# A change to a kernel

A Trainium2 kernel in raw Bass. Each change is traced through the code before it is run; then its result is given, and at the end why.

## The inputs

The reference program's inputs, by name, type and shape:

~~~text
x: float32 [4, 256, 256]
ctx_2048: float32 [4, 256, 256]
L0_ffn_gate_w: float32 [64, 256]
L0_ffn_e_bias: float32 [64]
L0_ffn_gate_proj: float32 [64, 176, 256]
L0_ffn_up_proj: float32 [64, 176, 256]
L0_ffn_down_proj: float32 [64, 256, 176]
L0_ffn_shared_gate_w: float32 [352, 256]
L0_ffn_shared_up_w: float32 [352, 256]
L0_ffn_shared_down_w: float32 [256, 352]
~~~

## The kernel

This version passes the check below. Parts that the changes do not touch are left out, as marked.

~~~python
import concourse.bass as bass
from concourse import mybir
from contextlib import ExitStack
def xattn_moe_kernel(
    nc: bass.Bass,
    x: bass.AP,
    ctx_kn: bass.AP,
    gate_kn: bass.AP,
    e_bias: bass.AP,
    w_gu: bass.AP,
    w_down: bass.AP,
# ... lines 12 to 18 stand in the diff
    ALU = mybir.AluOpType
    ACT = mybir.ActivationFunctionType
    X = mybir.AxisListType.X
    P = 128
    T, H = x.shape
    BATCH = ctx_kn.shape[0]
    E = gate_kn.shape[1]
    I = w_down.shape[1]
    GU = 2 * I
    C = T // P
    CPB = C // BATCH
    HC = C // 2
# ... lines 31 to 37 stand in the diff
    SW = [min(P, IS - a) for a in range(0, IS, P)]
    NS = len(SW)
    TH = T // 2
    assert E & (E - 1) == 0
    assert I0 <= P and I % 2 == 0
    MAX_SLOTS = (T * TOPK + E * (P - 1)) // P
    R = 4
    LAST = 4
    CL = C // LAST
    BLOCK = 8
    QUADS = -(-MAX_SLOTS // R)
    AHEAD = R + 2
    COLS = max(R * QUADS + AHEAD, R * (QUADS + 1) + 3)
# ... lines 51 to 53 left out
    with ctx:
        def sb(name, shape, dt=fp32):
            return ctx.enter_context(nc.sbuf_tensor(name, shape, dt))
        def sem(name):
            return ctx.enter_context(nc.semaphore(name))
        ident = sb("ident", [P, P])
        ident_bf = sb("ident_bf", [P, P], bf16)
        ones_bf = sb("ones_bf", [P, P], bf16)
        tri_bf = sb("tri_bf", [P, P], bf16)
        trie_bf = sb("trie_bf", [E, 2, E], bf16)
        ones_f = sb("ones_f", [P, P])
        tie = sb("tie", [P, NGROUP, NGROUP])
# ... lines 66 to 72 stand in the diff
        gate_sb = sb("gate_sb", [P, KB, E])
        bias_sb = sb("bias_sb", [P, E])
# ... lines 75 to 82 left out
        early = sb("early", [P, 3 * C * H])
# ... lines 84 to 107 left out
        x1 = sb("x1", [P, C, H])
        xf = sb("xf", [P, C, H])
        xfT = sb("xfT", [P, KB, T])
        scores = sb("scores", [P, C, E])
# ... lines 112 to 117 left out
        gmask = sb("gmask", [P, C * NGROUP])
        masked = sb("masked", [P, C, E])
# ... lines 120 to 126 stand in the diff
        ntl = sb("ntl", [E, 1])
        ntl_bf = sb("ntl_bf", [E, P], bf16)
        nh_bf = sb("nh_bf", [E, 2], bf16)
        has = sb("has", [E, 1])
        base = sb("base", [P, E])
        cum_col = sb("cum_col", [E, 2])
        pos = sb("pos", [P, C, E])
# ... lines 134 to 136 left out
        posj_h = sb("posj_h", [P, C, 8], fp16)
        posp_h = sb("posp_h", [P, C, 8], fp16)
# ... lines 139 to 145 stand in the diff
        idx_tab = sb("idx_tab", [P, COLS], i32)
        slot_tab = sb("slot_tab", [1, 2], i32)
        nth_tab = sb("nth_tab", [1, COLS], i32)
        quad_tab = sb("quad_tab", [1, QUADS + 1, 2, R], i32)
        used_tab = sb("used_tab", [1, E + 1], i32)
        first_tab = sb("first_tab", [1, E + 1], i32)
        sizes = sb("sizes", [1, 2], i32)
        quads_f = sb("quads_f", [1, 2])
        last_used = sb("last_used", [1, 1])
        s_silu = early[:, 3 * C * H - 2 * TH:3 * C * H].rearrange("p (b t) -> p b t", b=2)
# ... lines 156 to 168 stand in the diff
        gu_lo = sb("gu_lo", [P, 2, KB * GU], fp32r)
        silu = early_t[:, 0:2 * I].rearrange("p (b i) -> p b i", b=2)
# ... lines 171 to 177 stand in the diff
        ld_c, ld_gate, ld_bias, ld_sh = (sem(n) for n in ("ld_c", "ld_gate", "ld_bias", "ld_sh"))
        cqs_ok, dqq_ok, qs_ok, qv_ok, cq2_ok = (sem(n) for n in ("cqs_ok", "dqq_ok", "qs_ok", "qv_ok", "cq2_ok"))
        made = sem("made")
        dve = sem("dve")
        ln_var, ln_std = sem("ln_var"), sem("ln_std")
        camax_ok, camaxT_ok, cmx_v, cmx_ok, cbc_ok = (sem(n) for n in ("camax_ok", "camaxT_ok", "cmx_v", "cmx_ok", "cbc_ok"))
        cv_ok, cm_ok, cq_ok, t_ok, tx_ok = (sem(n) for n in ("cv_ok", "cm_ok", "cq_ok", "t_ok", "tx_ok"))
        xq_ok, xqT_ps, xqT_ok, att_ps, att_used = (sem(n) for n in ("xq_ok", "xqT_ps", "xqT_ok", "att_ps", "att_used"))
        xf_ok, xfT_ps, xfT_ok, logit_ps, score_ok = (sem(n) for n in ("xf_ok", "xfT_ps", "xfT_ok", "logit_ps", "score_ok"))
        mask_ok, cnt_ps, ntl_ok, cum_ps = (sem(n) for n in ("mask_ok", "cnt_ps", "ntl_ok", "cum_ps"))
        ohs_ok, ohj_ok, ohp_ok = (sem(n) for n in ("ohs_ok", "ohj_ok", "ohp_ok"))
        tab_ps, ge_ok, slot_ps, regs_ok, tabs_ok = (sem(n) for n in ("tab_ps", "ge_ok", "slot_ps", "regs_ok", "tabs_ok"))
        rows_st, cw_ok, zero_ok = sem("rows_st"), sem("cw_ok"), sem("zero_ok")
        sh_fin_v = sem("sh_fin_v")
        sh_gu, sh_act, sh_up, sh_int, sh_out, sh_outc, sh_fin = (
            sem(n) for n in ("sh_gu", "sh_act", "sh_up", "sh_int", "sh_out", "sh_outc", "sh_fin"))
# ... lines 194 to 209 stand in the diff
            return dram[0:T, 0:(cols or dram.shape[1])].rearrange("(c p) h -> p c h", p=P)
        ATT_BUFFER = [0, 1, 2, 0, 1, 0, 1, 0]
# ... lines 212 to 218 stand in the diff
                    with eng.Fori(first, first + BLOCK, 2) as pair:
# ... lines 220 to 226 stand in the diff
            eng.dma_start(d_ring[:, r, :, :], w_down[bass.ds(e, 1), :, :].rearrange("a (s p) h -> p (a s) h", p=I0)).then_inc(d_in[r], 16)
        def quads_of(eng):
            return eng.value_load(sizes[0:1, 0:1], min_val=1, max_val=QUADS)
        SLOT_ROWS = [(0, COLS), (COLS, COLS), (2 * COLS, E + 1), (2 * COLS + E + 1, E + 1)]
        SHARED = ["u0", "u1", "u2", "d0", "u3", "d1", "u4", "d2", "u5", "d3", "d4", "d5", "d6", "d7"]
        ONE_HOTS_AT = {"u3": [0], "d1": [1, 2], "u4": [3, 4], "d2": [5, 6], "u5": [7]}
        def gather(pool, r):
            pool.wait_ge(rows_st, 48)
            pool.sem_inc(pool_go, 1)
            pool.indirect_dma_start(
                out=rows[:, r, :], out_offset=None, in_=xfw,
                in_offset=bass.IndirectOffsetOnAxis(ap=gidx[:, r:r + 1], axis=0),
                bounds_check=T + P - 1, oob_is_err=True).then_inc(row_in[r], 16)
        def add_chunk(pool, c):
            pool.wait_ge(sh_outc, c + 1)
            pool.tensor_tensor(fin[:, c, :], s_out[:, c % 2, :], x1[:, c, :], ALU.add).then_inc(sh_fin, 1)
        def vector_out(v, c):
            v.wait_ge(sh_out, c + 1)
            v.tensor_tensor(fin[:, c, :], OB[c % 2][:, 0:H], x1[:, c, :], ALU.add).then_inc(sh_fin_v, 1)
        def shared_out(act, c):
            act.wait_ge(sh_out, c + 1)
            if c >= 2:
                act.wait_ge(sh_fin, c - 1)
            act.activation(s_out[:, c % 2, :], OB[c % 2][:, 0:H], ACT.Copy).then_inc(sh_outc, 1)
        def rows_high(act, b):
            act.activation(r_hi[:, b, :, :], XT[b][:, 0:H].rearrange("p (k t) -> p k t", k=KB), ACT.Copy).then_inc(rhi_ok, 1)
        def number(eng, register):
            return eng.snap(register, min_val=0, max_val=E - 1)
        def four_registers(eng, name):
            return [eng.alloc_register(f"{name}{r}") for r in range(R)]
        def load_quad(eng, registers, quad, numbers_only=False):
            part = quad_tab[0:1, bass.ds(quad, 1), (1 if numbers_only else 0):2, :]
            eng.load(registers, part.rearrange("p q a r -> p (q a r)"))
        def weights_high(act, nth, b):
            act.activation(gu_hi[:, b:b + 1, :], gu_ring[:, bass.ds(nth % R, 1), :], ACT.Copy).then_inc(ghi_ok, 1)
        def weights_low(v, nth, b, count):
            v.wait_ge(ghi_ok, count)
            v.tensor_tensor(gu_lo[:, b:b + 1, :], gu_ring[:, bass.ds(nth % R, 1), :], gu_hi[:, b:b + 1, :].bitcast(fp32),
                            ALU.subtract).then_inc(glo_ok, 1)
        def rows_low(v, b, count):
# ... lines 267 to 274 stand in the diff
            v.tensor_tensor(inter[:, b, :], silu[:, b, :], GB[b][:, I:GU], ALU.mult).then_inc(inter_ok, 1)
        def shared_gate(act, u):
# ... lines 277 to 280 left out
            act.activation(s_silu[0:w, u % 2, :], bank[2 + 2 * (u % 2)][0:w, :], ACT.Silu).then_inc(sh_act, 1)
            act.activation(s_up[0:w, u % 2, :], bank[3 + 2 * (u % 2)][0:w, :], ACT.Copy).then_inc(sh_up, 1)
        @block.sync
        def _(sp):
            for h in range(2):
                sp.dma_start(x_sb[:, h * HC:(h + 1) * HC, :],
                             x[h * HC * P:(h + 1) * HC * P, :].rearrange("(c p) n -> p c n", p=P)).then_inc(ld_x[h], 16)
            sp.dma_start(c_sb[:, :, :], ctx_kn.rearrange("b (k p) n -> p (b k) n", p=P)).then_inc(ld_c, 16)
            sp.dma_start(gate_sb[:, :, :], gate_kn.rearrange("(k p) e -> p k e", p=P)).then_inc(ld_gate, 16)
            sp.dma_start(bias_sb[:, :], e_bias.partition_broadcast(P)).then_inc(ld_bias, 16)
            sp.dma_start(sgu_sb[:, :, :], ws_gu).then_inc(ld_sh, 16)
            full = IS // P * P
# ... lines 293 to 303 stand in the diff
            def first_slot(n):
                return sp.value_load(first_tab[0:1, bass.ds(n, 1)], min_val=1, max_val=MAX_SLOTS)
            def announce(loaded, place, loads, there):
                sp.wait_ge(loaded[place], loads * 16)
                sp.sem_inc(there, 1)
            experts = [used_expert(r) for r in range(3)]
            for r in range(3):
                load_gu(sp, experts[r], r)
            announce(gu_in, 0, 1, gu_there)
            experts.append(used_expert(3))
            load_down(sp, experts[0], 0)
            announce(gu_in, 1, 1, gu_there)
            load_gu(sp, experts[3], 3)
            load_down(sp, experts[1], 1)
            announce(gu_in, 2, 1, gu_there)
            announce(d_in, 0, 1, down_there)
            load_down(sp, experts[2], 2)
            announce(gu_in, 3, 1, gu_there)
# ... lines 322 to 329 stand in the diff
            sp.wait_ge(glo_ok, first)
            load_gu(sp, e, 0)
            with sp.Fori(0, E // R - 1) as i:
                with sp.If(i < rings):
                    e, first = used_expert(i * R + R), first_slot(i * R + 1)
                    for r in range(R):
                        e_next, first_next = used_expert(i * R + (R + r + 1)), first_slot(i * R + (r + 2))
                        sp.wait_ge(glo_ok, first_next)
                        load_gu(sp, e_next, (r + 1) % R)
                        announce(gu_in, r, i + 2, gu_there)
                        sp.wait_ge(out_ps, first)
                        load_down(sp, e, r)
                        announce(d_in, (r - 1) % R, i + (1 if r == 0 else 2), down_there)
# ... lines 343 to 348 stand in the diff
            def step(ins):
                steps[0] += 1
                ins.then_inc(made, 1)
            def cut(t, pattern, mult, op, fill):
                pool.affine_select(out=t, in_=t, compare_op=op, fill=fill, base=0, pattern=pattern,
                                   channel_multiplier=mult).then_inc(made, 1)
                steps[0] += 1
            step(pool.memset(ident[:, :], 0.0))
            step(pool.memset(ident_bf[:, :], 0.0))
            step(pool.memset(tri_bf[:, :], 1.0))
            step(pool.memset(trie_bf[:, :, :], 1.0))
# ... lines 360 to 366 stand in the diff
            cut(tri_bf[:, :], [[1, P]], -1, ALU.is_gt, 0.0)
            cut(trie_bf[:, :, :], [[-1, 2], [1, E]], -1, ALU.is_ge, 0.0)
            cut(tie[:, :, :], [[1, NGROUP], [-1, NGROUP]], 0, ALU.is_gt, 0.0)
            step(pool.iota(iota_row[:, :], pattern=[[1, COLS]], base=0, channel_multiplier=0,
                           allow_small_or_imprecise_dtypes=True))
            step(pool.iota(iota_k[:, :, :], pattern=[[1, COLS], [0, TOPK]], base=0, channel_multiplier=0,
                           allow_small_or_imprecise_dtypes=True))
            step(pool.iota(part_pad[:, :], pattern=[[0, 1]], base=T + 1, channel_multiplier=1,
# ... lines 375 to 384 stand in the diff
            pool.wait_ge(cq_ok, 1)
            pool.tensor_tensor(cq_flat[:, 0:HALF_C], cv[:, 0:HALF_C], cm[:, 0:HALF_C], ALU.subtract).then_inc(cq_ok, 1)
            for c in range(C):
                pool.wait_ge(t_ok, KB * (c + 1))
                pool.tensor_tensor(att[:, ATT_BUFFER[c], :], att[:, ATT_BUFFER[c], :], x_sb[:, c, :], ALU.add).then_inc(tx_ok, 1)
            for what in SHARED[:-HC]:
                n = int(what[1])
                if what[0] == "u":
# ... lines 393 to 395 left out
                    pool.tensor_tensor(s_int[0:w, n, :], s_silu[0:w, n % 2, :], s_up[0:w, n % 2, :], ALU.mult).then_inc(sh_int, 1)
                else:
                    add_chunk(pool, n)
# ... lines 399 to 432 stand in the diff
            act.activation(std[:, :], var_e[:, :], ACT.Sqrt).then_inc(ln_std, 1)
            act.wait_ge(cqs_ok, 1)
            act.wait_ge(ld_c, 16)
            for s in range(C * KB):
                a, n = s // KB, s % KB
                act.activation(cv[:, s * P:(s + 1) * P], c_sb[:, a, n * P:(n + 1) * P], ACT.Copy,
                               scale=cqs[:, s:s + 1]).then_inc(cv_ok, 1)
            act.wait_ge(qs_ok, 2)
            for s in range(C, C * KB):
                c, k = s // KB, s % KB
                act.activation(qv[:, s * P:(s + 1) * P], ln[:, c, k * P:(k + 1) * P], ACT.Copy,
                               scale=qs[:, s:s + 1]).then_inc(qv_ok, 1)
# ... lines 445 to 447 left out
            for h in range(2):
                act.wait_ge(xqT_ps, h + 1)
                act.activation(xqT[:, h * HC:(h + 1) * HC, :, :], bank[2 + h][:, :].bitcast(bf16).rearrange(
                    "p (c k t) -> p c k t", c=HC, k=KB), ACT.Copy).then_inc(xqT_ok, 1)
                act.wait_ge(dqq_ok, CPB)
                for c in range(h * HC, (h + 1) * HC):
# ... lines 454 to 457 left out
                    for n in range(KB):
                        act.activation(att[:, b, n * P:(n + 1) * P], bank[ATT_BANKS[b][0]][:, n * P:(n + 1) * P], ACT.Copy,
                                       scale=dqq[:, c, 0, n:n + 1]).then_inc(t_ok, 1)
                    if c == HC + 1:
                        second_root(0)
            for h in range(2):
                for b in range(h * HC // 2, (h + 1) * HC // 2):
                    act.wait_ge(xfT_ps, b + 1)
                    act.activation(xfT[:, :, 2 * b * P:(2 * b + 2) * P].rearrange("p k (c t) -> p c k t", t=P),
                                   bank[b % 2][:, :].rearrange("p (c k t) -> p c k t", c=2, k=KB), ACT.Copy).then_inc(xfT_ok, 1)
# ... lines 468 to 470 left out
                act.activation(scores[:, h * HC:(h + 1) * HC, :], bank[4 + h][:, 0:HC * E].rearrange(
                    "p (c e) -> p c e", c=HC), ACT.Sigmoid).then_inc(score_ok, 1)
            for what in SHARED[:-HC]:
                if what[0] == "u":
# ... lines 475 to 480 stand in the diff
                                   scale=token1[:, c:c + 1]).then_inc(ohj_ok, 1)
            act.wait_ge(regs_ok, 1)
            quads = quads_of(act)
# ... lines 484 to 486 left out
            for f in range(2):
                nth = number(act, first_nths[f])
# ... lines 489 to 494 left out
            act.activation(silu[:, 0, :], GB[0][:, 0:I], ACT.Silu).then_inc(silu_ok, 1)
# ... lines 496 to 502 stand in the diff
                                   ACT.Copy).then_inc(iT_ok, 1)
                    act.wait_ge(rT_ps, i * R + (r + 3))
                    rows_high(act, r % 2)
                    nth = number(act, nths[r])
                    if r == R - 1:
                        load_quad(act, nths, i + 1, numbers_only=True)
                    act.wait_ge(gu_there, (nth & (E - 1)) + 1)
# ... lines 510 to 518 stand in the diff
            made_by = [0]
            def step(ins):
                made_by[0] += 1
                ins.then_inc(dve, 1)
            def settle():
                v.wait_ge(dve, made_by[0])
            def norm_stats(src, c0, c1):
# ... lines 526 to 531 left out
                v.tensor_scalar(var_e[:, c0:c1], mv[:, c0:c1, 1], LN_EPS, None, ALU.add).then_inc(ln_var, 1)
# ... lines 533 to 551 left out
            def scales(src, floor, mul, div, to):
# ... lines 553 to 556 left out
                v.tensor_scalar(mul[:, :], mul[:, :], FP8_MAX, None, ALU.mult).then_inc(to, 1)
                v.tensor_scalar(div[:, :], div[:, :], 1.0 / FP8_MAX, None, ALU.mult).then_inc(to, 1)
# ... lines 559 to 566 left out
            v.tensor_scalar(var_e[:, :], mv[:, :, 1], LN_EPS, None, ALU.add).then_inc(ln_var, 1)
# ... lines 568 to 574 left out
            v.tensor_reduce(cmx[:, :], bank[0][0:16, 0:P], X, ALU.max).then_inc(cmx_v, 1)
            v.wait_ge(cmx_v, 1)
            v.tensor_scalar(cdiag[:, :], ident[0:16, 0:16], cmx[:, 0:1], None, ALU.mult).then_inc(cmx_ok, 1)
# ... lines 578 to 587 left out
            for h in range(CPB):
                v.tensor_tensor(
                    dqq[:, h::CPB, :, :], dq[:, :].rearrange("p (c k) -> p c k", k=KB)[:, h::CPB, :].unsqueeze(3)
                    .to_broadcast([P, BATCH, KB, KB]), cdq[:, :].rearrange("p (b k n) -> p b k n", b=BATCH, k=KB),
                    ALU.mult).then_inc(dqq_ok, 1)
# ... lines 593 to 613 left out
            def attend(c):
                v.wait_ge(att_ps, 2 * c + 2)
                v.wait_ge(tx_ok, c + 1)
                for n in range(KB):
                    cols = slice(n * P, (n + 1) * P)
                    ins = v.scalar_tensor_tensor(x1[:, c, cols], bank[ATT_BANKS[ATT_BUFFER[c]][1]][:, cols], dqq[:, c, 1, n:n + 1],
                                                 att[:, ATT_BUFFER[c], cols], ALU.mult, ALU.add)
                    if n == KB - 1:
                        ins.then_inc(att_used, 1)
# ... lines 623 to 631 left out
            for c in range(HC):
                normalise(xf, x1, c).then_inc(xf_ok, 1)
# ... lines 634 to 639 left out
            for c in range(HC, C):
                normalise(xf, x1, c).then_inc(xf_ok, 1)
            v.wait_ge(ld_bias, 16)
            for h in range(2):
# ... lines 644 to 666 left out
                step(v.tensor_tensor(masked[:, cs, :].rearrange("p c (g s) -> p (c g) s", s=GSZ),
                                     choice[:, cs, :].rearrange("p c (g s) -> p (c g) s", s=GSZ),
                                     gmask[:, gs].unsqueeze(2).to_broadcast([P, HC * NGROUP, GSZ]), ALU.mult))
# ... lines 670 to 674 left out
                    step(v.match_replace(replaced[:, c, :], top8[:, c, :], masked[:, c, :], -3.0e38))
# ... lines 676 to 682 stand in the diff
            step(v.tensor_scalar(ntl[:, :], cnt[:, :], ROUND, ROUND, ALU.add, ALU.subtract))
            settle()
            step(v.tensor_scalar(has[:, :], ntl[:, :], 1.0, None, ALU.min))
            step(v.tensor_copy(ntl_bf[:, :], ntl[:, 0:1].to_broadcast([E, P])))
            v.tensor_copy(nh_bf[:, 0:1], ntl[:, :]).then_inc(ntl_ok, 1)
# ... lines 688 to 694 stand in the diff
            step(v.reciprocal(winv[:, :], wsum[:, :]))
# ... lines 696 to 712 stand in the diff
                step(v.max(pos8[:, c, :], pos[:, c, :]))
            settle()
            step(v.tensor_scalar(posj[:, :, :], pos8[:, :, :], 1.0 / P, -1.0 / P - HALF, ALU.mult, ALU.add))
            settle()
            step(v.tensor_scalar(posj[:, :, :], posj[:, :, :], ROUND, ROUND, ALU.add, ALU.subtract))
            settle()
            step(v.tensor_copy(posj_h[:, :, :], posj[:, :, :]))
            step(v.tensor_scalar(posp[:, :, :], posj[:, :, :], -float(P), -1.0, ALU.mult, ALU.add))
# ... lines 721 to 723 left out
            def register_tables():
# ... lines 725 to 737 left out
                v.tensor_scalar(sizes[:, :], quads_f[:, :], ROUND, ROUND, ALU.add, ALU.subtract).then_inc(regs_ok, 1)
# ... lines 739 to 744 stand in the diff
                v.tensor_tensor(oh_p[:, c, :, :], posp_h[:, c, :].unsqueeze(1).to_broadcast([P, P, TOPK]),
                                iota_k[:, 0:P, :], ALU.is_equal).then_inc(ohp_ok, 1)
            quads = quads_of(v)
            experts, nths = four_registers(v, "v_expert"), four_registers(v, "v_nth")
            first_experts, first_nths = four_registers(v, "v_first_expert")[:2], four_registers(v, "v_first_nth")
            load_quad(v, experts + nths, 0)
            v.load(first_experts, slot_tab[0:1, :])
            v.load(first_nths, nth_tab[0:1, 0:R])
            v.wait_ge(tab_ps, 1)
            step(v.tensor_scalar(padv[:, :], bank[0][:, 0:COLS], 0.0, part_pad[:, 0:1], ALU.is_equal, ALU.mult))
            settle()
            v.scalar_tensor_tensor(idx_tab[:, :], bank[0][:, 0:COLS], -1.0, padv[:, :], ALU.add, ALU.add).then_inc(tabs_ok, 1)
            v.wait_ge(tabs_ok, 1)
            for r in range(R):
                v.tensor_copy(gidx[:, r:r + 1], idx_tab[:, r:r + 1]).then_inc(gidx_ok, 1)
            for c in range(HC, C):
                vector_out(v, c)
                if c < HC + 2:
                    weights_low(v, number(v, first_nths[c - HC]), c - HC, c - HC + 1)
# ... lines 764 to 788 stand in the diff
            pe.wait_ge(camax_ok, 1)
            pe.transpose(bank[0][0:16, 0:P], camax[:, :], ident[:, :]).then_inc(camaxT_ok, 1)
            pe.wait_ge(cmx_ok, 1)
            pe.matmul(bank[1][:, 0:16], ones_f[0:16, :], cdiag[:, :], start=True, stop=True).then_inc(cbc_ok, 1)
            for h in range(2):
                pe.wait_ge(xq_ok, h + 1)
                to = bank[2 + h][:, :].bitcast(bf16).rearrange("p (c k t) -> p c k t", c=HC, k=KB)
                for c in range(HC):
                    for k in range(KB):
                        ins = pe.transpose(to[:, c, k, :], xq[:, h * HC + c, k * P:(k + 1) * P], ident_bf[:, :])
                ins.then_inc(xqT_ps, 1)
# ... lines 800 to 810 left out
            def turn_normalised(h):
                for c in range(h * HC, (h + 1) * HC):
                    pe.wait_ge(xf_ok, c + 1)
                    for k in range(KB):
                        at = ((c % 2) * KB + k) * P
                        ins = pe.transpose(bank[(c // 2) % 2][:, at:at + P], xf[:, c, k * P:(k + 1) * P], ident[:, :])
                    if c % 2:
                        ins.then_inc(xfT_ps, 1)
            def logits(h):
                pe.wait_ge(ld_gate, 16)
                for c in range(h * HC, (h + 1) * HC):
                    pe.wait_ge(xfT_ok, c // 2 + 1)
                    at = (c - h * HC) * E
                    for k in range(KB):
                        ins = pe.matmul(bank[4 + h][:, at:at + E], xfT[:, k, c * P:(c + 1) * P], gate_sb[:, k, :],
                                        start=(k == 0), stop=(k == KB - 1))
                ins.then_inc(logit_ps, 1)
            def shared_gate_up(u):
# ... lines 829 to 834 left out
                for which in range(2):
                    for k in range(KB):
                        at = which * IS + s * P
                        ins = pe.matmul(bank[2 + which + 2 * (u % 2)][0:SW[s], :], sgu_sb[:, k, at:at + SW[s]],
                                        xfT[:, k, h * TH:(h + 1) * TH], start=(k == 0), stop=(k == KB - 1))
                ins.then_inc(sh_gu, 1)
            def shared_down(c):
                h, at = c // HC, (c % HC) * P
                pe.wait_ge(sh_int, NS * (h + 1))
                if c >= HC + 2:
                    pe.wait_ge(sh_fin_v, c - HC - 1)
                elif c >= 2:
                    pe.wait_ge(sh_outc, c - 1)
                for s in range(NS):
                    ins = pe.matmul(OB[c % 2][:, 0:H], s_int[0:SW[s], h * NS + s, at:at + P], sd_sb[0:SW[s], s, :],
                                    start=(s == 0), stop=(s == NS - 1))
                ins.then_inc(sh_out, 1)
            def counts():
# ... lines 853 to 857 left out
                for c in range(C):
                    ins = pe.matmul(bank[1][0:E, 0:1], mask_bf[:, c, :], ones_bf[:, 0:1], start=(c == 0), stop=(c == C - 1))
                ins.then_inc(cnt_ps, 1)
            def cumulate():
                pe.wait_ge(ntl_ok, 2)
                pe.matmul(bank[1][:, 0:2 * E], ntl_bf[:, :], trie_bf[:, :, :].rearrange("p a e -> p (a e)"), start=True, stop=True)
                pe.matmul(bank[1][0:E, 2 * E:2 * E + 2], trie_bf[:, 0, :], nh_bf[:, :], start=True, stop=True).then_inc(cum_ps, 1)
            def slot_experts():
                pe.wait_ge(ge_ok, 2)
                rows_of = ((ones_f[0:E, 0:1], slot_ge), (has[:, 0:1], slot_ge), (ones_f[0:E, 0:1], used_ge), (ntl[:, 0:1], used_ge))
# ... lines 868 to 874 stand in the diff
                        pe.wait_ge(ohj_ok, c + 1)
                        pe.wait_ge(ohp_ok, c + 1)
                    ins = pe.matmul(bank[0][:, 0:COLS], oh_p[:, c, :, n % 8], oh_j[:, c, :, n % 8], start=(n == 0), stop=(n == C * 8 - 1))
                ins.then_inc(tab_ps, 1)
            turn_normalised(0)
            logits(0)
            pe.wait_ge(ld_sh, 48)
# ... lines 882 to 888 stand in the diff
                    routing()
            def turn_rows(r, b):
                for k in range(KB):
                    ins = pe.transpose(XT[b][:, k * P:(k + 1) * P], rows[:, r, k * P:(k + 1) * P], ident[:, :])
                ins.then_inc(rT_ps, 1)
            def gate_up(b):
                parts = [(gu, r, k) for k in range(KB) for gu, r in ((gu_hi, r_hi), (gu_lo, r_hi), (gu_hi, r_lo))]
                for s, (gu, r, k) in enumerate(parts):
                    ins = pe.matmul(GB[b][:, 0:GU], r[:, b, k, :], gu[:, b, k * GU:(k + 1) * GU],
                                    start=(s == 0), stop=(s == len(parts) - 1))
                ins.then_inc(gu_ps, 1)
            pe.wait_ge(tabs_ok, 1)
            for f in range(2):
                pe.wait_ge(row_in[f], 16)
# ... lines 903 to 905 left out
            gate_up(0)
# ... lines 907 to 913 stand in the diff
                    turn_rows((r + 2) % R, b)
                    pe.wait_ge(inter_ok, i * R + (r + 1))
                    for s in range(2):
                        ins = pe.transpose(IT[b][0:I0, s * P:(s + 1) * P], inter[:, b, s * I0:(s + 1) * I0], ident[:, :])
                    ins.then_inc(iT_ps, 1)
                    pe.wait_ge(glo_ok, i * R + (r + 2))
                    pe.wait_ge(rT_ok, i * R + (r + 2))
                    gate_up((r + 1) % 2)
                    nth = number(pe, nths[r])
                    place = bass.ds(nth % R, 1)
                    pe.wait_ge(down_there, (nth & (E - 1)) + 1)
                    if r == R - 1:
                        pe.load(nths, nth_tab[0:1, bass.ds(i * R + R, R)])
                    pe.wait_ge(iT_ok, i * R + (r + 1))
                    for s in range(2):
                        ins = pe.matmul(OB[b][:, 0:H], iT[:, b, s, :], d_ring[:, place, s, :], start=(s == 0), stop=(s == 1))
                    ins.then_inc(out_ps, 1)
            loop_over_quads(pe, quads, quad)
def kernel(x, ctx_2048, L0_ffn_gate_w, L0_ffn_e_bias, L0_ffn_gate_proj, L0_ffn_up_proj, L0_ffn_down_proj,
# ... lines 933 to 949 left out
    host = {
        "x": xs.reshape(t, h),
        "ctx_kn": arr(ctx_2048).transpose(0, 2, 1),
        "gate_kn": gate_w.T,
# ... lines 954 to 957 left out
        "ws_down": arr(L0_ffn_shared_down_w).T,
    }
    host = {k: np.ascontiguousarray(v) for k, v in host.items()}
# ... lines 961 to 969 stand in the diff
~~~

## The check

Each version is built for the chip and then run in the instruction-level simulator with its race detector on. The run must end, and the outputs must be finite and agree with the reference within bounds. A version can fail by a data race, a semaphore race, a deadlock, NaN or inf, wrong values, a read of memory that it has not written, or a refusal by the build. The simulator fills memory that was never written with NaN and refuses most reads of bytes that still belong to an earlier tile. The race detector takes semaphore waits and drains, with what follows from them, as order. Queue order serves between TensorE's matmuls and transposes, except in the row-tile case below; on another engine it does not order a compute instruction's write after an earlier compute instruction's read, whatever the distance. It also counts as data races, when nothing orders them, two engines on one PSUM bank and 32-partition quadrant, reads included; two matmuls from different row tiles of one tiling mode into one bank and quadrant; and two Pool instructions in which different Q7 cores both read or both write the same 16 partitions, the cores being counted from each operand's start partition. A wait on an engine's compute instruction covers its earlier compute instructions. Most reads of SBUF or PSUM bytes last written under another tensor's name are refused, padding included.

## Change 1, to the kernel above

~~~diff
--- before.py
+++ after.py
@@ -12,7 +12,7 @@
     ws_gu: bass.AP,
     ws_down: bass.AP,
     xfw: bass.AP,
-    acc: list,
+    planes: bass.AP,
     out: bass.AP,
 ):
     fp32, fp32r, bf16, fp16, i32 = mybir.dt.float32, mybir.dt.float32r, mybir.dt.bfloat16, mybir.dt.float16, mybir.dt.int32
@@ -31,7 +31,7 @@
     KB = H // P
     TOPK, NGROUP, TOPG = 8, 8, 4
     GSZ = E // NGROUP
-    ROW = H + E
+    ROW = H + 2 * E
     LN_EPS, FP8_MAX, ACT_EPS, W_EPS, SCALE = 1e-5, 448.0, 1e-4, 1e-6, 2.5
     I0 = I // 2
     IS = ws_down.shape[0]
@@ -66,7 +66,8 @@
         iota_row = sb("iota_row", [P, COLS])
         part_pad = sb("part_pad", [P, 1])
         token1 = sb("token1", [P, C])
-        zeros = sb("zeros", [P, ROW])
+        pad_row = sb("pad_row", [P, ROW])
+        token8 = sb("token8", [P, C])
         xc = sb("xc", [P, C * H + BATCH * KB * H])
         x_sb = xc[:, 0:C * H].rearrange("p (c h) -> p c h", c=C)
         c_sb = xc[:, C * H:].rearrange("p (a n) -> p a n", n=H)
@@ -120,7 +121,9 @@
         top8 = sb("top8", [P, C, 8])
         replaced = sb("replaced", [P, C, E])
         mask_bf = sb("mask_bf", [P, C, E], bf16)
-        cw = sb("cw", [P, C, E])
+        cwd = sb("cwd", [P, C, 2, E])
+        cw, dest = cwd[:, :, 0, :], cwd[:, :, 1, :]
+        maskT = sb("maskT", [E, T], bf16)
         wsum = sb("wsum", [P, C])
         winv = sb("winv", [P, C])
         cnt = sb("cnt", [E, 1])
@@ -139,7 +142,8 @@
         iota_k = sb("iota_k", [P, COLS, TOPK], fp16)
         oh_p = xc[:, 0:C * P * TOPK // 2].bitcast(fp16).rearrange("p (c q k) -> p c q k", c=C, k=TOPK)
         oh_s = early[:, 0:C * 8 * COLS // 2].bitcast(fp16).rearrange("p (c j k) -> p c j k", c=C, k=TOPK)
-        oh_j = sb("oh_j", [P, C, COLS, TOPK], fp16)
+        oh_j_f = sb("oh_j_f", [P, C * COLS * TOPK // 2])
+        oh_j = oh_j_f[:, :].bitcast(fp16).rearrange("p (c j k) -> p c j k", c=C, k=TOPK)
         slot_ge = sb("slot_ge", [E, COLS])
         used_ge = sb("used_ge", [E, E + 1])
         padv = sb("padv", [P, COLS])
@@ -156,13 +160,13 @@
         s_up = early_q[:, :].rearrange("p (b t) -> p b t", b=2)
         s_int = sb("s_int", [P, 2 * NS, TH])
         s_out = sb("s_out", [P, 2, H])
-        fin = sb("fin", [P, C, H])
+        fin = x1
         gu_ring = early_c[:, 0:R * KB * GU].rearrange("p (r n) -> p r n", r=R)
         d_ring = sb("d_ring", [I0, R, 2, H])
         rows = sb("rows", [P, R, ROW])
-        wcol = sb("wcol", [P, R])
+        wcol = sb("wcol", [P, 2 * R])
         gidx = sb("gidx", [P, R], i32)
-        sidx = sb("sidx", [P, R], i32)
+        sidx = sb("sidx", [P, 2 * R], i32)
         r_hi = sb("r_hi", [P, 2, KB, P], fp32r)
         r_lo = sb("r_lo", [P, 2, KB, P], fp32r)
         gu_hi = sb("gu_hi", [P, 2, KB * GU], fp32r)
@@ -171,7 +175,10 @@
         inter = early_t[:, 2 * I:4 * I].rearrange("p (b i) -> p b i", b=2)
         iT = early_c[0:I0, R * KB * GU:R * KB * GU + 4 * P].rearrange("p (b s t) -> p b s t", b=2, s=2)
         y = early_cq[:, :].rearrange("p (r h) -> p r h", r=R)
-        y0, y1 = x_sb, c_sb
+        RANKS = TOPK * H
+        s_int_f = s_int[:, :, :].rearrange("p u t -> p (u t)")
+        homes = [(early, 3), (xc, 2), (oh_j_f, 2), (s_int_f, 1)]
+        back = [home[:, n * RANKS:(n + 1) * RANKS].rearrange("p (k h) -> p k h", k=TOPK) for home, count in homes for n in range(count)]
         bank = [ctx.enter_context(nc.psum_tensor(f"bank{b}", [P, 512], fp32)) for b in range(8)]
         XT, GB, IT, OB = bank[0:2], bank[2:4], bank[4:6], bank[6:8]
         ld_x = [sem(f"ld_x{h}") for h in range(2)]
@@ -194,16 +201,16 @@
         row_in = [sem(f"row_in{r}") for r in range(R)]
         gu_in = [sem(f"gu_in{r}") for r in range(R)]
         d_in = [sem(f"d_in{r}") for r in range(R)]
-        acc_in = [sem(f"acc_in{a}") for a in range(2)]
-        acc_half = sem("acc_half")
+        y_st = [sem(f"y_st{r}") for r in range(R)]
+        maskT_ps, maskT_ok, rank_ps, rank_free = (sem(n) for n in ("maskT_ps", "maskT_ok", "rank_ps", "rank_free"))
         pool_go = sem("pool_go")
         gu_there, down_there = sem("gu_there"), sem("down_there")
         wcol_ok = sem("wcol_ok")
-        gidx_ok, sidx_ok = sem("gidx_ok"), sem("sidx_ok")
+        gidx_ok = sem("gidx_ok")
         rhi_ok, ghi_ok, glo_ok = sem("rhi_ok"), sem("ghi_ok"), sem("glo_ok")
         rT_ps, rT_ok, gu_ps, silu_ok, inter_ok, iT_ps, iT_ok, out_ps, y_ok = (
             sem(n) for n in ("rT_ps", "rT_ok", "gu_ps", "silu_ok", "inter_ok", "iT_ps", "iT_ok", "out_ps", "y_ok"))
-        acc_ld = [sem(f"acc_ld{c}") for c in range(LAST)]
+        back_in = [sem(f"back_in{c}") for c in range(C)]
         y_sum, done = sem("y_sum"), sem("done")
         block = ctx.enter_context(nc.Block())
         def chunks(dram, cols=None):
@@ -212,7 +219,7 @@
         ATT_BANKS = [(4, 6), (5, 7), (0, 1)]
         ATT_AFTER = {c: max(d for d in range(c) if ATT_BUFFER[d] == ATT_BUFFER[c])
                      for c in range(C) if ATT_BUFFER[c] in ATT_BUFFER[:c]}
-        MADE = 17
+        MADE = 19
         def loop_over_quads(eng, quads, quad):
             with eng.Fori(0, QUADS, BLOCK) as first:
                 with eng.If(first < quads):
@@ -220,7 +227,7 @@
                         for n in range(2):
                             i = (pair + n).with_bounds(min_val=0, max_val=QUADS - 1)
                             with eng.If(i < quads):
-                                quad(i)
+                                quad(i, n)
         def load_gu(eng, e, r):
             eng.dma_start(gu_ring[:, r, :], w_gu[bass.ds(e, 1), :, :].rearrange("a p n -> (a p) n")).then_inc(gu_in[r], 16)
         def load_down(eng, e, r):
@@ -267,8 +274,9 @@
             v.wait_ge(rhi_ok, count)
             v.tensor_tensor(r_lo[:, b, :, :], XT[b][:, 0:H].rearrange("p (k t) -> p k t", k=KB), r_hi[:, b, :, :].bitcast(fp32),
                             ALU.subtract).then_inc(rT_ok, 1)
-        def copy_weight(v, e, r):
-            v.tensor_copy(wcol[:, r:r + 1], rows[:, r, bass.ds(e + H, 1)]).then_inc(wcol_ok, 1)
+        def copy_weight(v, e, r, place):
+            v.tensor_copy(sidx[:, place:place + 1], rows[:, r, bass.ds(e + (H + E), 1)])
+            v.tensor_copy(wcol[:, place:place + 1], rows[:, r, bass.ds(e + H, 1)]).then_inc(wcol_ok, 1)
         def combine(v, r, count):
             v.wait_ge(silu_ok, count)
             b = r % 2
@@ -293,11 +301,11 @@
             sp.dma_start(sd_sb[:, 0:IS // P, :], ws_down[0:full, :].rearrange("(s p) h -> p s h", p=P)).then_inc(ld_sh, 16)
             sp.dma_start(sd_sb[0:IS - full, IS // P, :], ws_down[full:IS, :]).then_inc(ld_sh, 16)
             sp.wait_ge(made, MADE)
-            sp.dma_start(xfw[T:T + P, :], zeros[:, :]).then_inc(rows_st, 16)
+            sp.dma_start(xfw[T:T + P, :], pad_row[:, :]).then_inc(rows_st, 16)
             sp.wait_ge(xf_ok, C)
             sp.dma_start(chunks(xfw, H), xf[:, :, :]).then_inc(rows_st, 16)
-            sp.wait_ge(cw_ok, 1)
-            sp.dma_start(xfw[0:T, H:ROW].rearrange("(c p) h -> p c h", p=P), cw[:, :, :]).then_inc(rows_st, 16)
+            sp.wait_ge(cw_ok, 2)
+            sp.dma_start(xfw[0:T, H:ROW].rearrange("(c p) h -> p c h", p=P), cwd[:, :, :, :].rearrange("p c a e -> p c (a e)")).then_inc(rows_st, 16)
             sp.wait_ge(regs_ok, 1)
             def used_expert(n):
                 return sp.value_load(used_tab[0:1, bass.ds(n, 1)], min_val=0, max_val=E - 1)
@@ -322,8 +330,6 @@
             announce(d_in, 1, 1, down_there)
             load_down(sp, experts[3], 3)
             announce(d_in, 2, 1, down_there)
-            sp.wait_ge(sh_fin, HC)
-            sp.dma_start(chunks(acc[0])[:, 0:HC, :], fin[:, 0:HC, :]).then_inc(acc_half, 16)
             e, first = used_expert(R), first_slot(1)
             rings = sp.value_load(sizes[0:1, 1:2], min_val=0, max_val=E // R - 1)
             quads = quads_of(sp)
@@ -343,6 +349,14 @@
                         e, first = e_next, first_next
             announce(gu_in, 0, rings + 2, gu_there)
             announce(d_in, R - 1, rings + 1, down_there)
+            for r in range(R):
+                sp.wait_ge(y_st[r], quads * 16 + 16)
+            for c in range(C):
+                sp.dma_start(back[c], planes[c * TOPK * P:(c + 1) * TOPK * P, :].rearrange("(p k) h -> p k h", k=TOPK)).then_inc(back_in[c], 16)
+            for c in range(C):
+                sp.wait_ge(y_sum, c + 1)
+                sp.dma_start(out[c * P:(c + 1) * P, :], fin[:, c, :]).then_inc(done, 16)
+            sp.wait_ge(done, 16 * C)
         @block.gpsimd
         def _(pool):
             steps = [0]
@@ -360,7 +374,7 @@
             step(pool.memset(tie[:, :, :], 1.0))
             step(pool.memset(ones_bf[:, :], 1.0))
             step(pool.memset(ones_f[:, :], 1.0))
-            step(pool.memset(zeros[:, :], 0.0))
+            step(pool.memset(pad_row[:, :], 0.0))
             pool.wait_ge(made, steps[0])
             cut(ident[:, :], [[-1, P]], 1, ALU.not_equal, 1.0)
             cut(ident_bf[:, :], [[-1, P]], 1, ALU.not_equal, 1.0)
@@ -375,10 +389,15 @@
                            allow_small_or_imprecise_dtypes=True))
             step(pool.iota(token1[:, :], pattern=[[P, C]], base=1, channel_multiplier=1,
                            allow_small_or_imprecise_dtypes=True))
+            step(pool.iota(token8[:, :], pattern=[[P * TOPK, C]], base=0, channel_multiplier=TOPK,
+                           allow_small_or_imprecise_dtypes=True))
+            step(pool.iota(pad_row[:, H + E:ROW], pattern=[[0, E]], base=T * TOPK, channel_multiplier=1,
+                           allow_small_or_imprecise_dtypes=True))
             assert steps[0] == MADE
-            for a in range(2):
-                pool.dma_start(acc[a][T:T + P, :], zeros[:, 0:H]).then_inc(acc_in[a], 16)
-            pool.dma_start(chunks(acc[1]), zeros[:, 0:H].unsqueeze(1).to_broadcast([P, C, H])).then_inc(acc_in[1], 16)
+            pool.wait_ge(made, MADE)
+            for r in range(R):
+                ps = slice(r * P // R, (r + 1) * P // R)
+                pool.dma_start(planes[TOPK * T:TOPK * T + P, :][ps, :], pad_row[ps, 0:H]).then_inc(y_st[r], 16)
             pool.wait_ge(cv_ok, C * KB)
             pool.wait_ge(cm_ok, 1)
             pool.tensor_tensor(cv[:, 0:HALF_C], cv[:, 0:HALF_C], cm[:, 0:HALF_C], ALU.add).then_inc(cq_ok, 1)
@@ -399,34 +418,24 @@
             for r in range(R):
                 pool.wait_ge(gidx_ok, r + 1)
                 gather(pool, r)
-            pool.wait_ge(sh_fin_v, HC)
-            pool.dma_start(chunks(acc[0])[:, HC:C, :], fin[:, HC:C, :]).then_inc(acc_in[0], 16)
-            pool.wait_ge(acc_half, 16)
             for f in range(2):
                 pool.wait_ge(gidx_ok, R + f + 1)
                 gather(pool, f)
             quads = quads_of(pool)
-            def quad(i):
+            def quad(i, odd):
                 for r in range(R):
                     pool.wait_ge(wcol_ok, i * R + (r + 3))
                     pool.wait_ge(gidx_ok, i * R + (r + AHEAD + 1))
                     gather(pool, (r + 2) % R)
-                    pool.wait_ge(sidx_ok, i * R + (r + 1))
                     pool.wait_ge(y_ok, i * R + (r + 1))
-                    pool.wait_ge(acc_in[r % 2], i * (16 * R // 2) + (32 + 16 * (r // 2)))
                     pool.sem_inc(pool_go, 1)
+                    place = odd * R + r
                     pool.indirect_dma_start(
-                        out=acc[r % 2], out_offset=bass.IndirectOffsetOnAxis(ap=sidx[:, r:r + 1], axis=0),
-                        in_=y[:, r, :], in_offset=None, bounds_check=T + P - 1, oob_is_err=True,
-                        compute_op=ALU.add).then_inc(acc_in[r % 2], 16)
+                        out=planes, out_offset=bass.IndirectOffsetOnAxis(ap=sidx[:, place:place + 1], axis=0),
+                        in_=y[:, r, :], in_offset=None, bounds_check=TOPK * T + P - 1, oob_is_err=True).then_inc(y_st[r], 16)
             loop_over_quads(pool, quads, quad)
             for r in range(R):
                 pool.wait_ge(row_in[r], quads * 16 + (32 if r < 2 else 16))
-            for a in range(2):
-                pool.wait_ge(acc_in[a], quads * (16 * R // 2) + 32)
-            pool.sem_inc(pool_go, 1)
-            pool.dma_start(acc[0][0:T, :], acc[1][0:T, :], accum_op=ALU.add, max_dma_last_dim=H * 4).then_inc(done, 16)
-            pool.wait_ge(done, 16)
         @block.scalar
         def _(act):
             act.wait_ge(ln_var, 1)
@@ -475,6 +484,10 @@
                     shared_gate(act, int(what[1]))
                 else:
                     shared_out(act, int(what[1]))
+                if what == "u3":
+                    for h in range(2):
+                        act.wait_ge(maskT_ps, h + 1)
+                        act.activation(maskT[:, h * TH:(h + 1) * TH], bank[0][0:E, 0:TH], ACT.Copy).then_inc(maskT_ok, 1)
                 for c in ONE_HOTS_AT.get(what, []):
                     act.wait_ge(ohs_ok, c + 1)
                     act.activation(oh_j[:, c, :, :], oh_s[:, c, :, :], ACT.Copy,
@@ -496,7 +509,7 @@
             nth = number(act, first_nths[2])
             act.wait_ge(gu_there, (nth & (E - 1)) + 1)
             weights_high(act, nth, 0)
-            def quad(i):
+            def quad(i, odd):
                 for r in range(R):
                     act.wait_ge(iT_ps, i * R + (r + 1))
                     act.activation(iT[:, r % 2, :, :], IT[r % 2][0:I0, 0:2 * P].rearrange("p (s t) -> p s t", s=2),
@@ -510,9 +523,10 @@
                     act.wait_ge(gu_ps, i * R + (r + 2))
                     act.activation(silu[:, (r + 1) % 2, :], GB[(r + 1) % 2][:, 0:I], ACT.Silu).then_inc(silu_ok, 1)
                     weights_high(act, nth, (r + 1) % 2)
-                    act.wait_ge(acc_in[r % 2], i * (16 * R // 2) + 16 * (r // 2 + 1))
+                    act.wait_ge(y_st[r], i * 16 + 16)
                     act.wait_ge(out_ps, i * R + (r + 1))
-                    act.activation(y[:, r, :], OB[r % 2][:, 0:H], ACT.Copy, scale=wcol[:, r:r + 1]).then_inc(y_ok, 1)
+                    place = odd * R + r
+                    act.activation(y[:, r, :], OB[r % 2][:, 0:H], ACT.Copy, scale=wcol[:, place:place + 1]).then_inc(y_ok, 1)
             loop_over_quads(act, quads, quad)
         @block.vector
         def _(v):
@@ -676,7 +690,7 @@
                 settle()
                 v.tensor_tensor(mask_bf[:, cs, :], replaced[:, cs, :], masked[:, cs, :], ALU.not_equal).then_inc(mask_ok, 1)
             v.wait_ge(mask_ok, 2)
-            step(v.tensor_tensor(cw[:, :, :], scores[:, :, :], mask_bf[:, :, :], ALU.mult))
+            step(v.tensor_tensor(cw, scores[:, :, :], mask_bf[:, :, :], ALU.mult))
             v.wait_ge(cnt_ps, 1)
             step(v.tensor_scalar(cnt[:, :], bank[1][0:E, 0:1], 1.0 / P, (P - 1.0) / P - HALF, ALU.mult, ALU.add))
             settle()
@@ -688,7 +702,7 @@
             settle()
             v.tensor_copy(nh_bf[:, 1:2], has[:, :]).then_inc(ntl_ok, 1)
             settle()
-            step(v.tensor_reduce(wsum[:, :], cw[:, :, :], X, ALU.add))
+            step(v.tensor_reduce(wsum[:, :], cw, X, ALU.add))
             settle()
             step(v.tensor_scalar(wsum[:, :], wsum[:, :], 1e-20, None, ALU.add))
             settle()
@@ -696,17 +710,18 @@
             settle()
             step(v.tensor_scalar(winv[:, :], winv[:, :], SCALE, None, ALU.mult))
             settle()
-            v.tensor_tensor(cw[:, :, :], cw[:, :, :], winv[:, :].unsqueeze(2).to_broadcast([P, C, E]), ALU.mult).then_inc(cw_ok, 1)
+            v.tensor_tensor(cw, cw, winv[:, :].unsqueeze(2).to_broadcast([P, C, E]), ALU.mult).then_inc(cw_ok, 1)
             v.wait_ge(cum_ps, 1)
             step(v.tensor_scalar(base[:, :], bank[1][:, E:2 * E], float(P), 1.0, ALU.mult, ALU.add))
             step(v.tensor_copy(cum_col[:, :], bank[1][0:E, 2 * E:2 * E + 2]))
             step(v.tensor_scalar(quads_f[:, 0:1], bank[1][0:1, E - 1:E], 1.0 / R, (R - 1.0) / R - 0.375, ALU.mult, ALU.add))
             settle()
-            step(v.tensor_tensor(pos[:, :, :], bank[0][:, :].rearrange("p (c e) -> p c e", c=C),
-                                 base[:, :].unsqueeze(1).to_broadcast([P, C, E]), ALU.add))
+            v.tensor_tensor(pos[:, :, :], bank[0][:, :].rearrange("p (c e) -> p c e", c=C),
+                            base[:, :].unsqueeze(1).to_broadcast([P, C, E]), ALU.add).then_inc(rank_free, 1)
             v.tensor_scalar(slot_ge[:, :], iota_row[0:E, :], cum_col[:, 0:1], None, ALU.is_ge).then_inc(ge_ok, 1)
             v.tensor_scalar(used_ge[:, :], iota_row[0:E, 0:E + 1], cum_col[:, 1:2], None, ALU.is_ge).then_inc(ge_ok, 1)
             settle()
+            v.wait_ge(rank_free, 1)
             step(v.tensor_tensor(pos[:, :, :], pos[:, :, :], mask_bf[:, :, :], ALU.mult))
             settle()
             for c in range(C):
@@ -739,6 +754,9 @@
                 v.wait_ge(regs_ok, 1)
             for c in range(C):
                 if c == HC:
+                    v.wait_ge(rank_ps, 1)
+                    v.tensor_tensor(dest, bank[0][:, :].rearrange("p (c e) -> p c e", c=C),
+                                    token8[:, :].unsqueeze(2).to_broadcast([P, C, E]), ALU.add).then_inc(cw_ok, 1)
                     register_tables()
                 v.tensor_tensor(oh_s[:, c, :, :], posj_h[:, c, :].unsqueeze(1).to_broadcast([P, COLS, TOPK]),
                                 iota_k[:, :, :], ALU.is_equal).then_inc(ohs_ok, 1)
@@ -764,25 +782,34 @@
             for f in range(2):
                 v.wait_ge(rT_ps, f + 1)
                 rows_low(v, f, f + 1)
-                copy_weight(v, number(v, first_experts[f]), f)
+                copy_weight(v, number(v, first_experts[f]), f, f)
                 v.tensor_copy(gidx[:, f:f + 1], idx_tab[:, R + f:R + f + 1]).then_inc(gidx_ok, 1)
             combine(v, 0, 1)
             weights_low(v, number(v, first_nths[2]), 0, 3)
-            def quad(i):
+            def quad(i, odd):
                 for r in range(R):
                     g = (r + 2) % R
                     v.wait_ge(rT_ps, i * R + (r + 3))
                     rows_low(v, r % 2, i * R + (r + 3))
-                    copy_weight(v, number(v, experts[r]), g)
+                    copy_weight(v, number(v, experts[r]), g, (odd * R + r + 2) % (2 * R))
                     combine(v, (r + 1) % R, i * R + (r + 2))
                     v.tensor_copy(gidx[:, g:g + 1], idx_tab[:, bass.ds(i * R + (r + AHEAD), 1)]).then_inc(gidx_ok, 1)
-                    v.wait_ge(acc_in[r % 2], i * (16 * R // 2) + 16 * (r // 2 + 1))
-                    v.tensor_copy(sidx[:, r:r + 1], idx_tab[:, bass.ds(i * R + r, 1)]).then_inc(sidx_ok, 1)
                     nth = number(v, nths[r])
                     if r == R - 1:
                         load_quad(v, experts + nths, i + 1)
                     weights_low(v, nth, (r + 1) % 2, i * R + (r + 4))
             loop_over_quads(v, quads, quad)
+            v.wait_ge(sh_fin, HC)
+            v.wait_ge(sh_fin_v, HC)
+            for c in range(C):
+                v.wait_ge(back_in[c], 16)
+                step(v.tensor_tensor(back[c][:, 0:4, :], back[c][:, 0:4, :], back[c][:, 4:8, :], ALU.add))
+                settle()
+                step(v.tensor_tensor(back[c][:, 0:2, :], back[c][:, 0:2, :], back[c][:, 2:4, :], ALU.add))
+                settle()
+                step(v.tensor_tensor(back[c][:, 0, :], back[c][:, 0, :], back[c][:, 1, :], ALU.add))
+                settle()
+                v.tensor_tensor(fin[:, c, :], fin[:, c, :], back[c][:, 0, :], ALU.add).then_inc(y_sum, 1)
         @block.tensor
         def _(pe):
             pe.wait_ge(made, MADE)
@@ -868,7 +895,21 @@
                 for (a, n), (weight, beyond) in zip(SLOT_ROWS, rows_of):
                     ins = pe.matmul(bank[1][0:1, a:a + n], weight, beyond[:, :], start=True, stop=True)
                 ins.then_inc(slot_ps, 1)
+            def ranks():
+                for h in range(2):
+                    if h == 0:
+                        pe.wait_ge(rank_free, 1)
+                    else:
+                        pe.wait_ge(maskT_ok, 1)
+                    for c in range(HC):
+                        ins = pe.matmul(bank[0][0:E, c * P:(c + 1) * P], mask_bf[:, h * HC + c, :], ident_bf[:, :], start=True, stop=True)
+                    ins.then_inc(maskT_ps, 1)
+                pe.wait_ge(maskT_ok, 2)
+                for c in range(C):
+                    ins = pe.matmul(bank[0][:, c * E:(c + 1) * E], maskT[:, c * P:(c + 1) * P], trie_bf[:, 1, :], start=True, stop=True)
+                ins.then_inc(rank_ps, 1)
             def places():
+                pe.wait_ge(cw_ok, 2)
                 for n in range(C * 8):
                     c = n // 8
                     if n % 8 == 0:
@@ -882,7 +923,7 @@
             shared_gate_up(0)
             turn_normalised(1)
             logits(1)
-            between = {"u2": [counts], "d0": [cumulate], "u3": [slot_experts], "d3": [places]}
+            between = {"u2": [counts], "d0": [cumulate], "u3": [slot_experts, ranks], "d3": [places]}
             for what in SHARED[1:]:
                 (shared_gate_up if what[0] == "u" else shared_down)(int(what[1]))
                 for routing in between.get(what, []):
@@ -907,7 +948,7 @@
             nths = four_registers(pe, "pe_nth")
             pe.load(nths, nth_tab[0:1, 0:R])
             quads = quads_of(pe)
-            def quad(i):
+            def quad(i, odd):
                 for r in range(R):
                     b = r % 2
                     pe.wait_ge(row_in[(r + 2) % R], i * 16 + (16 if r + 2 < R else 32))
@@ -961,9 +1002,9 @@
     nc = bacc.Bacc("TRN2", target_bir_lowering=False, num_devices=1)
     fp32 = mybir.dt.float32
     ins = [nc.dram_tensor(k, v.shape, mybir.dt.from_np(v.dtype), kind="ExternalInput").ap() for k, v in host.items()]
-    xfw = nc.dram_tensor("xfw", (t + 128, h + e), fp32).ap()
-    out = nc.dram_tensor("out", (t + 128, h), fp32, kind="ExternalOutput").ap()
-    acc = [out, nc.dram_tensor("acc1", (t + 128, h), fp32).ap()]
-    xattn_moe_kernel(nc, *ins, xfw, acc, out)
+    xfw = nc.dram_tensor("xfw", (t + 128, h + 2 * e), fp32).ap()
+    planes = nc.dram_tensor("planes", (8 * t + 128, h), fp32).ap()
+    out = nc.dram_tensor("out", (t, h), fp32, kind="ExternalOutput").ap()
+    xattn_moe_kernel(nc, *ins, xfw, planes, out)
     r = run_bass_kernel_spmd(nc, [host], core_ids=[0])
-    return r.results[0]["out"][:t].reshape(b, s, h)
+    return r.results[0]["out"].reshape(b, s, h)
~~~

### Trace

1. The diff in order.
- Arguments: `acc` becomes `planes`. `ROW` grows to H + 2E.
- `zeros` becomes `pad_row`; `token8` is new.
- `cw` becomes a view of `cwd`, beside `dest`; `maskT` is new.
- `oh_j` becomes an fp16 view of `oh_j_f`.
- `fin = x1`; `wcol` and `sidx` widen to 2R.
- `back` is laid over `early`, `xc`, `oh_j_f` and `s_int`.
- Semaphores: `acc_in`, `acc_half`, `sidx_ok` and `acc_ld` leave; `y_st`, `maskT_ps`, `maskT_ok`, `rank_ps`, `rank_free` and `back_in` come.
- `MADE` becomes 19; `quad(i, n)`.
- `copy_weight` also fills `sidx`.
- SP: `cw_ok` 2, a tail of reloads and stores. Pool: plane pad writes, a plain scatter. ACT: `maskT` copies, the `y_st` wait. Vector: `dest` and the final sum. PE: `ranks` in bank 0.
- Host shapes.

2. Shapes. `bank[b % 2]` splits into c=2, k=KB, t=128 over 512 columns, so KB=2 and H=256. The `xqT` view gives HC=4, so C=8 and T=1024. `bank[0]` as (c e) gives E=64. The ACT loop `a = s // KB` over 16 steps gives BATCH*KB=8, so BATCH=4. MAX_SLOTS=127, QUADS=32, COLS=135.

3. Do the homes hold `back`? RANKS=2048. `early` is 6144, which is 3 ranks. `xc` is 2048+2048=4096, which is 2. `oh_j_f` is 8·135·4=4320 against 4096. `s_int` has 2·NS·TH; six "u" units give 6·512=3072 against 2048. That makes eight chunks, all fitting. The loss of `fin` (8 KiB) exceeds the additions, so space closes.

4. Constants. `MADE` rises by the two iotas to 19. The `pad_row` iota follows `pool.wait_ge(made, steps[0])`, which covers its memset. The pad DMAs follow `wait_ge(made, MADE)` on both SP and Pool.

5. Are ranks right? `trie_bf` keeps 1 where e - p - a >= 0, so a=1 means p < e, and the matmul counts selected experts below e: 0 to 7. `token8` is 8·(128c+p). `dest` is token·8+rank, matching "(p k) h -> p k h". With eight experts per token, all 8192 rows that are read get written. Integers this small are exact in fp32.

6. Bank 0 through `ranks`. The old content is read by the `pos` add, which increments `rank_free`. PE waits for that, writes columns 0:512 on partitions 0:64, and increments `maskT_ps`. ACT copies and increments `maskT_ok`; PE waits 1 before the second half and 2 before the rank matmuls. Vector waits `rank_ps`, and `places` waits `cw_ok` 2 before reusing the bank. Each hand-over has its wait. All stationary operands start at partition 0, so there is no second row tile. `mask_bf` was already waited for by earlier work on PE.

7. Is there a cycle? ACT stops after `shared_gate(3)` for `maskT_ps`. PE has issued u3, then `slot_experts`, then `ranks`, which need only Vector's `ge_ok` and `rank_free`. Vector emits one-hots 0 to 3, then waits `rank_ps`; no ACT work past u3 is needed for it. No cycle appears. `pos` lost its `dve` increment, but `v.wait_ge(rank_free, 1)` precedes its next read.

8. `fin = x1`: each add reads and writes the same chunk elementwise. The earlier readers in `normalise` precede `xf_ok`, and `sh_out` follows from it through PE and ACT. Vector's tail waits `sh_fin` 4 and `sh_fin_v` 4. Nothing is left open here.

9. `sidx`/`wcol` places. Slot s has place s mod 8: at i=0, r=0 the copy goes to 2; at i=1, r=2 to (4+4)%8=0; slot 8 again uses 0. Pool's wait on `wcol_ok` i·4+r+3 exceeds slot s's count s+1, and the `sidx` copy precedes that increment. Before slot s+8 overwrites, ACT must have passed `y_st[r]` for y(s+4): PE's iteration s+5 waits for the `iT` copy issued after it, and `turn_rows` for s+8 comes later. The reader is done.

10. `y_st` counts. The initial DMA gives 16. ACT at i waits 16i+16, hence the preceding scatter of that r; the scatter follows `y_ok`, so increments on one semaphore never mingle. SP waits quads·16+16 for each r. This agrees at i=0, a middle quad and the last.

11. Is each home free when SP reloads it? `xc`, `oh_j_f` and `s_int` were last read by PE before the rows, covered through `out_ps`, `y_ok`, `y_st`. Vector's last `weights_low` in the final trip has no such successor and reads `gu_ring` in `early_c`. Whether that lies in `early` stands in left-out lines. But `load_gu` fills columns of `gu_ring` right after `regs_ok`, while `oh_s` occupies `early` 0:4320 and is still being written, and `gu_ring` spans R·KB·GU; a shared home would already conflict in the passing version. No finding is taken there.

12. The scatters' destination. Can two unordered DMAs name one row of `planes`? `pool.iota(pad_row[:, H + E:ROW], pattern=[[0, E]], base=T * TOPK, channel_multiplier=1)` gives every pad entry at partition p row 8192+p, whichever expert or slot. 8192 pairs over 64 experts average 128 each, so most experts have a partly filled slot; with pads at the top partitions, rows such as 8192+127 recur in many slots.

13. What orders them? The old code waited `acc_in[r % 2]` before each scatter. The new lines before scatter r are `wcol_ok`, `gidx_ok` and `y_ok` i·4+r+1. At i=0: scatter 0 goes after ACT saw `y_st[0]` 16; scatter 1 after `y_st[1]` 16. Neither requires `y_st[0]` to reach 32. That wait comes first at ACT i=1, r=0. So scatters 0 to 3 may be in flight together. The Trainium skill's page on DMA states that two DMAs through the same engine are not ordered and that the completion semaphore is the ordering available.

14. The initial pad writes: slice 3 (rows 8192+96 on) increments `y_st[3]`, which is first waited for at ACT r=3. The data of the pad rows are not read afterwards, as `back` takes rows 0 to 8191, so values are unharmed; scatter against scatter remains two unordered writes to the same DRAM bytes.

15. Tail of Vector and SP: each tree add is followed by `settle()`, the last raises `y_sum`, SP stores per chunk and waits `done` 128. In-place adds use equal halves. This is sound.

16. Forecast. Values, counts and hand-overs come out consistent. The fault standing is the unordered pad-row writes in `planes`, scatter against scatter. It depends on the detector following an indirect DMA's DRAM destination, which the printed lines do not settle; if it does, a data race is reported first. Should the version pass, the riskiest access is that scatter, with `act.wait_ge(y_st[r], i * 16 + 16)` not ordering the scatters of other r just before it.

Verdict before the run: it fails with a data race (chance of passing: 42 in 100).

### Result

The version failed with a data race.

~~~text
RaceCondition: Single-core race (core 0)
WRITE(planes) without proper synchronization with prior op WRITE(planes) that updates y_st0 to 64, but this WRITE only waited on y_st0 >= 48. Both are SDMA packets (numbered per (queue, engine) ring, over the whole run, in the order their producers registered them): prior is packet #27 on SWDGE queue 0 (qPoolDynamic) engine 0; current is packet #29 on SWDGE queue 0 (qPoolDynamic) engine 0: same ring (engine 0), but no packet from #27 up to (not including) #29 carries DMB or WB, and a bit on the later packet itself orders nothing before it. Remedy: DMB or WB on the earlier packet (or one betwee [cut]
Prior Instruction I-627 :  PL DMACopy out=[dt.float32@planes_set:[[256, 8320], [1, 256]]] in=[dt.float32@early_cq_set:[[1024, 128], [1, 256]], dt.int32@sidx_set:[[8, 128], [1, 1]], R[Pool_val_8319_625]] queue=qPoolDynamic mode=Copy oob_is_err=True cce_op=AluOpType.bypass single_packet=False ant_dge_precooked=False  update:S[y_st0]+=16
Current Instruction I-645 :  PL DMACopy out=[dt.float32@planes_set:[[256, 8320], [1, 256]]] in=[dt.float32@early_cq_set+256:[[1024, 128], [1, 256]], dt.int32@sidx_set+1:[[8, 128], [1, 1]], R[Pool_val_8319_643]] queue=qPoolDynamic mode=Copy oob_is_err=True cce_op=AluOpType.bypass single_packet=False ant_dge_precooked=False  update:S[y_st1]+=16
~~~

## Trying a fix

Steps 12 to 14 found this. The prior write is scatter 0 of i=2, taking `y_st0` from 48 to 64; the current write is scatter 1, knowing only 48. Pool must wait for the preceding scatter, and first for all four pad slices.

~~~diff
--- before.py
+++ after.py
@@ -422,4 +422,6 @@
                 pool.wait_ge(gidx_ok, R + f + 1)
                 gather(pool, f)
+            for r in range(R):
+                pool.wait_ge(y_st[r], 16)
             quads = quads_of(pool)
             def quad(i, odd):
@@ -429,4 +431,5 @@
                     gather(pool, (r + 2) % R)
                     pool.wait_ge(y_ok, i * R + (r + 1))
+                    pool.wait_ge(y_st[(r - 1) % R], i * 16 + (16 if r == 0 else 32))
                     pool.sem_inc(pool_go, 1)
                     place = odd * R + r
~~~

Scatter 0 waits for `y_st[3]` at 16i+16; scatters 1 to 3 wait for their predecessor at 16i+32. Every earlier scatter has then landed, and the waits before the loop cover the pad slices. The counted increments come from DMAs that Pool has already issued, so neither a cycle nor a mingled count appears. What remains is the tail: the reload into `back` and the sums were never reached by the failing run. Chance of passing: 80 in 100.

The patched version passed the check.

The run confirms the order, the reload into `back` and the sums; the patched version was not run on a chip. The patch adds more order than needed: scatters to distinct token rows wait too, so no two overlap. "Pool must wait" is too strong: the `pad_row` iota, which sends all padding of a partition to one row, is another place to mend. The waits before the loop were not tested alone.

## Why change 1 failed

Two writes of the same DRAM bytes need an order between them, which in this kernel is a completion wait; the message would also take a DMB or WB bit on the earlier packet. The rule comes from the message, and the DMA page of the Trainium skill agrees: one ring does not order two writes. Before the change, Pool's wait on `acc_in[r % 2]` put each scatter after the earlier ones into the same tensor.

On a chip the race is real, but `back` reads rows 0 to 8191 only, and padded slots carry zeros. By the code, only the checker objects.

The trace in hindsight. Steps 12 and 13 decided it: one pad row per partition for every slot, and a wait that does not cover the scatters of other r just before. Step 7's "need only" leaves out the waits of `ranks` on ACT's `maskT_ok`, which step 6 has; ACT raises them right after `maskT_ps`, so its conclusion of no cycle stands. The result settles step 16's doubt: the detector does follow the scatter's destination, most likely row by row, since it reported i=2 rather than the first pair of scatters. Step 14's initial slices against an early scatter were not reported. Step 11 rested on left-out lines about `early_c`; the message shows `early_cq` as a tensor of its own, and the patched version keeps `back` and passes. Step 6 took PE's earlier wait for `mask_bf` from left-out lines. Step 5's range of 0 to 7 holds for selected experts; an unselected one above all eight counts 8, an entry that only a slot of that expert would read, and that token is in none.

To carry over. When a change splits one completion semaphore into one per ring place, check whether scatters of different places can name the same DRAM row, dummy rows for padding included.
